# A change to a kernel

A Trainium2 kernel in Tile for eight cores. Each change is traced through the code before it is run; then its result is given, and at the end why.

## The inputs

From the reference program:

~~~python
kernel_name = 'mk_adj_preln_d2_adj_r2_e70964'
_drawn_inputs = setup_float32
def setup_float32(seed: int=0):
    np.random.seed(seed)
    _w = jnp.asarray
    def _rec_inputs():
        import jax
        import jax.numpy as jnp
        _gk = jax.random.key(0)
        x = -0.0005207 + 1.001 * jax.random.normal(jax.random.fold_in(_gk, 1), (4096, 128), jnp.float32)
        _a = jax.random.bernoulli(jax.random.fold_in(_gk, 2), 0.00195312, (4096, 4096))
        _a = jnp.logical_or(_a, jnp.swapaxes(_a, -1, -2))
        _a = jnp.logical_or(_a, jnp.eye(4096, dtype=bool))
        _af = _a.astype(jnp.float32)
        _af = _af * jax.random.uniform(jax.random.fold_in(_gk, 3), (4096, 4096), jnp.float32, 0.05, 2.05)
        adj = _af
        return (x, adj)
    x, adj = _rec_inputs()
    def _L0_gnn_setup():
        import jax, jax.numpy as jnp
        import numpy as np
        N = 4096
        D = 128
        CUTOFF = 1.0
        MU = 1.0
        SIGMA = 0.5
        def sensitivity(r, mu, sigma):
            return jnp.exp(-(1.0 / r - 1.0 / mu) ** 2 / (2.0 * sigma * sigma))
        key = jax.random.key(0)
        k_z, k_d, k_w = jax.random.split(key, 3)
        z = jax.random.normal(k_z, (N, D), dtype=jnp.float32)
        dist_matrix = jax.random.uniform(k_d, (N, N), dtype=jnp.float32) * 2.0 + 0.05
        W = jax.random.normal(k_w, (D, D), dtype=jnp.float32)
        B = jnp.zeros((D,), dtype=jnp.float32)
        return {'z': z, 'dist_matrix': dist_matrix, 'W': W, 'B': B}
    _L0_gnn_all = _L0_gnn_setup()
    _L0_gnn_in = {k: v for k, v in _L0_gnn_all.items() if k in ('W', 'B')}
    del _L0_gnn_all
    def _L1_gnn_setup():
        import jax, jax.numpy as jnp
        import numpy as np
        N = 4096
        D_IN = 128
        D_OUT = 128
        key = jax.random.key(0)
        k1, k2, k3 = jax.random.split(key, 3)
        x = jax.random.normal(k1, (N, D_IN), dtype=jnp.float32)
        adj = jax.random.uniform(k2, (N, N), dtype=jnp.float32)
        W = jax.random.normal(k3, (D_OUT, D_IN), dtype=jnp.float32) * (1.0 / np.sqrt(D_IN))
        return {'x': x, 'adj': adj, 'W': W}
    _L1_gnn_all = _L1_gnn_setup()
    _L1_gnn_in = {k: v for k, v in _L1_gnn_all.items() if k in ('W',)}
    del _L1_gnn_all
    return {'x': x, 'adj': adj, 'L0_gnn_W': _L0_gnn_in['W'], 'L0_gnn_B': _L0_gnn_in['B'], 'L1_gnn_W': _L1_gnn_in['W']}
def setup_float32(seed=0):
    import zlib
    import numpy as np
    out = dict(_drawn_inputs(seed))
    spreads = {'L0_gnn_B': (0.0, 0.435)}
    factors = {}
    for name, (base, spread) in spreads.items():
        noise = np.random.default_rng([zlib.crc32(name.encode()), seed]).standard_normal(out[name].shape)
        drawn = base * np.exp(spread * noise) if base else spread * noise
        out[name] = jnp.asarray(drawn.astype(out[name].dtype))
    for name, factor in factors.items():
        out[name] = (out[name] * factor).astype(out[name].dtype)
    return out
def setup_inputs():
    return {k: jnp.asarray(v).astype(jnp.bfloat16) for k, v in setup_float32(0).items()}
~~~

## The kernel

This version passes the check below.

~~~python
import math
from contextlib import ExitStack
import concourse.bass as bass
from concourse import mybir
from concourse.libnrt import get_dma_mask_from_physical, logical_to_physical_core_id
BF = mybir.dt.bfloat16
F16 = mybir.dt.float16
F32 = mybir.dt.float32
I16 = mybir.dt.int16
U16 = mybir.dt.uint16
AF = mybir.ActivationFunctionType
OP = mybir.AluOpType
ET = mybir.EngineType
ALL = [list(range(8))]
CH = 4
NCH = 8
W = CH * 512
EPS = 1e-5
GSCALE = math.sqrt(math.pi) / 2.0
ONE = 0x3F80
LOW = 0x3E00
PIECES = ((0, 1), (2, 3))
EARLY = (1, 1, 1)
PAIRS = (0, 1)
ORDER = """
    heat:T heat:T d0:V heat:T heat:T a0:V heat:T stats:V heat:T p0:G heat:T d1:V deg1:T rs:A a1:V
    heat:T ln0:A hn:V heat:T p1:G deg2:T ex0:A d2:V a2:V deg0:T hT:A ia01:G p2:V ln1:A hm:T d3:V
    deg3:T ia00:V ex1:A a3:V heat:T q2:G sq0:A d4:V deg4:T ia11_0:G ia10_0:V a4:V heat:T heat:T p3:V
    ln2:A p4:G eg0:A d5:V deg5:T a5:V heat:T q3:V heat:T p5:G q4:V ex2:A d6:V deg6:T msg:A a6:V
    ln3:A heat:T ln4:A heat:T p6:V q5:G ex3:A deg7:T d7:V ex4:A q6:V ip3_0:G ln5:A a7:V heat:T ln6:A
    heat:T p7:V rdy:G ex5:A heat:T heat:T ex6:A q7:V heat:T ip2_0:V ln7:A ip6_1:G ia31_0:V arrive:D
    heat:T dsb:V ex7:A heat:T ia30_0:V ip6_0:G dct:T ia20_0:V ia11_1:V ia21_0:V g1_0:A ia61_0:G
    ia60_0:V ip5_1:V ip4_0:V ip7_0:V g23_0:A ip4_1:G m1_0:T ia40_0:V ia71_0:V m0:T ia70_0:V ia41_0:G
    ip5_0:V ia10_1:V g67_0:A ip2_1:V m23_0:T ia50_0:G ia51_0:V ip3_1:V ia41_1:V heat:T ia61_1:V
    ia21_1:G dcc:V g45_0:A ip7_1:V m67_0:T ia20_1:V diag:G ia60_1:V ia31_1:V heat:T ia51_1:V
    ia30_1:V ia71_1:G g1_1:A m45_0:T ia50_1:V xT:V g23_1:A dinv:G heat:T xa:V ia70_1:V xm:T heat:T
    ia40_1:G xb:V heat:T g67_1:A vm:T m1_1:T xt:V xp:G m23_1:T xz:V g45_1:A m67_1:T o:T m45_1:T
"""
def input_shard_spec():
    rows = ("core_a", "core_b", "hbm")
    return {"x": (rows, None), "adj": (rows, None)}
def kernel(tc, ins, outs):
    nc = tc.nc
    x, adj, w0, b0, w1 = (ins[k] for k in ("x", "adj", "L0_gnn_W", "L0_gnn_B", "L1_gnn_W"))
    out = outs[0]
    V, S, G, T = nc.vector, nc.scalar, nc.gpsimd, nc.tensor
    with (
        tc.sbuf_pool(name="sb", bufs=1) as sb,
        tc.sbuf_pool(name="wk", bufs=2) as wk,
        tc.psum_pool(name="pa", bufs=1) as pa,
        tc.psum_pool(name="pm", bufs=2) as pm,
        tc.psum_pool(name="pl", bufs=1) as pl,
        tc.manual_schedule(engines={ET.Activation, ET.DVE, ET.PE, ET.Pool, ET.SP}),
        ExitStack() as stack,
    ):
        msg_all = sb.tile([128, 8, 4, 128], BF, name="msg_all")
        z_all = [sb.tile([128, 8, 128], BF, name=f"z_all{b}") for b in range(4)]
        o_all = [sb.tile([128, 8, len(g), 128], BF, name=f"o_all{q}") for q, g in enumerate(PIECES)]
        shared = [msg_all[:]] + [z[:] for z in z_all] + [o[:] for o in o_all]
        xn = sb.tile([128, 4, 128], BF, name="xn")
        at_all = sb.tile([128, NCH * W + 512], BF, name="at_all")
        at = [at_all[:, c * W:(c + 1) * W].rearrange("p (k i) -> p k i", k=CH) for c in range(NCH)]
        w0s = sb.tile([128, 128], BF, name="w0s")
        w1s = sb.tile([128, 128], BF, name="w1s")
        b0s = sb.tile([1, 128], BF, name="b0s")
        S.dma_start(out=xn[:], in_=x[:, :].rearrange("(b p) d -> p b d", p=128))
        S.preload_act_table_set("natural_log_exp_and_others")
        flips = []
        for c in range(NCH):
            flips.append(nc.sync.dma_start_transpose(out=at[c], in_=adj[:, c * 512:(c + 1) * 512]))
            if c == 4:
                nc.sync.dma_start(out=w0s[:], in_=w0[:, :])
                nc.sync.dma_start(out=b0s[:], in_=b0[:].rearrange("(o d) -> o d", o=1))
        nc.sync.dma_start(out=w1s[:], in_=w1[:, :])
        pid = G.partition_id()
        ident = sb.tile([128, 128], BF, name="ident")
        G.memset(ident[:], 1.0)
        G.affine_select(out=ident[:], in_=ident[:], compare_op=OP.is_equal, fill=0.0, base=0, pattern=[[-1, 128]], channel_multiplier=1)
        ident32 = sb.tile([128, 128], F32, name="ident32")
        G.tensor_copy(ident32[:], ident[:])
        cmat = sb.tile([128, 128], BF, name="cmat")
        V.memset(cmat[:], 0.0)
        ones = sb.tile([128, 128], BF, name="ones")
        V.memset(ones[:], 1.0)
        mean_bf = sb.tile([128, 1], BF, name="mean_bf")
        V.memset(mean_bf[:], 1.0 / 128)
        mean_f = sb.tile([128, 1], F32, name="mean_f")
        V.memset(mean_f[:], 1.0 / 128)
        bias = sb.tile([128, 4], F32, name="bias")
        V.memset(bias[:, 0:1], -math.sqrt(2.0))
        V.memset(bias[:, 1:2], -1.0)
        V.memset(bias[:, 2:3], -math.log(GSCALE))
        V.memset(bias[:, 3:4], -2.0 - math.log(GSCALE))
        half = sb.tile([128, 4], F32, name="half")
        V.memset(half[:], -0.5)
        st = sb.tile([128, 4, 6], F32, name="st")
        mv = sb.tile([128, 4, 2], F32, name="mv")
        rs = sb.tile([128, 4], F32, name="rs")
        hn = sb.tile([128, 4, 128], BF, name="hn")
        hT = sb.tile([128, 4, 128], BF, name="hT")
        msg = sb.tile([128, 4, 128], BF, name="msg")
        xT = sb.tile([128, 512], BF, name="xT")
        w1T = sb.tile([128, 128], BF, name="w1T")
        dsb = sb.tile([128, 512], F32, name="dsb")
        dc = sb.tile([128, 8], F32, name="dc")
        dinv = sb.tile([128, 4], F32, name="dinv")
        deg_ps = pa.tile([128, 512], F32, name="deg_ps", tag="deg")
        agg_ps = [pa.tile([128, 256], F32, name=f"agg_ps{h}", tag=f"agg{h}") for h in range(2)]
        p1s, p2s, lns, vs, ips = ({} for _ in range(5))
        aa = sb.tile([128, NCH, CH, 512], BF, name="aa")
        hps, mps, dcp = [], [], []
        link = {}
        heat = pl.tile([128, 512], F32, name="heat", tag="l2")
        def warm(n):
            for _ in range(n):
                T.matmul(heat[:], lhsT=ident[:], rhs=ident[:, None, :].broadcast_to([128, 4, 128]), start=True, stop=True)
        def evac(E, out, in_, relu=False):
            if E is S:
                S.activation(out=out, in_=in_, func=AF.Relu) if relu else S.copy(out, in_)
            elif relu:
                V.tensor_scalar(out=out, in0=in_, scalar1=0.0, scalar2=None, op0=OP.max)
            else:
                V.tensor_copy(out, in_)
        def exchange(dst, src, k, how):
            cc, sems = link["cc"], link["sems"]
            cc.remote_dma_broadcast_einops(dst[:], src, remote_sem=sems[k], repeat=how)
            cc.wait_inc(sems[k], 16, acquire=[dst[:]])
        warm(8)
        xps = []
        def t_stats(E):
            xps.append(pl.tile([128, 4, 128], BF, name="xps", tag="l0"))
            for b in range(4):
                T.transpose(xps[0][:, b, :], xn[:, b, :], ident[:])
            warm(2)
            for b in range(4):
                V.bn_stats(out=st[:, b, :], in_=xn[:, b, :])
            for b in range(4):
                V.bn_aggr(out=mv[:, b, :], in_=st[:, b, :])
            V.tensor_scalar(out=rs[:], in0=mv[:, :, 1], scalar1=EPS, scalar2=None, op0=OP.add)
        def t_rs(E):
            S.activation(out=rs[:], in_=rs[:], func=AF.Ln)
            S.activation(out=rs[:], in_=rs[:], func=AF.Exp, scale=-0.5)
        def t_hn(E):
            for b in range(4):
                V.tensor_scalar(out=hn[:, b, :], in0=xn[:, b, :], scalar1=mv[:, b, 0:1], scalar2=rs[:, b:b + 1], op0=OP.subtract, op1=OP.mult)
            V.tensor_scalar(out=cmat[:], in0=ident[:], scalar1=-1.0 / 128, scalar2=None, op0=OP.add)
            hps.append(pm.tile([128, 4, 128], BF, name="hps", tag="m"))
            for b in range(4):
                T.transpose(hps[0][:, b, :], hn[:, b, :], ident[:])
        def t_hT(E):
            evac(E, hT[:], hps[0][:], relu=True)
        def t_msg(E):
            evac(E, msg[:], mps[0][:])
        def t_xT(E):
            evac(E, xT[:], xps[0][:].rearrange("p b d -> p (b d)"))
        def t_rdy(E):
            cc = link["cc"] = stack.enter_context(tc.collective(replica_groups=ALL, shared_outs=shared, sems=9))
            link["sems"] = cc.sems
            for sig in cc.barrier_signals:
                for f in flips:
                    tc.add_manual_dep(sig, f.ins.name, mybir.DependencyInfo(mybir.DependencyClass.Sync, mybir.DependencyReason.DATA), reason="transposes first")
            exchange(msg_all, msg[:], 0, "R p b d -> S p R b d")
        def own(b):
            return slice(256 * (b // 2) + b % 2, 256 * (b // 2) + 256, 2)
        wpp = []
        def t_dsb(E):
            V.tensor_scalar(out=dsb[:], in0=deg_ps[:], scalar1=1.0, scalar2=None, op0=OP.add)
        def t_dct(E):
            wpp.append(pl.tile([128, 128], BF, name="wps", tag="l1"))
            T.transpose(wpp[0][:], w1s[:], ident[:])
            dcp.append(pm.tile([128, 8], F32, name="dc_ps", tag="m"))
            dc_ps = dcp[0]
            for b in range(4):
                T.matmul(dc_ps[:, b:b + 1], lhsT=dsb[:, b * 128:(b + 1) * 128], rhs=mean_f[:], start=True, stop=True)
            for b in range(4):
                T.matmul(dc_ps[:, 4 + b:5 + b], lhsT=dsb[:, own(b)], rhs=mean_f[:], start=True, stop=True)
        def t_dcc(E):
            V.tensor_copy(w1T[:], wpp[0][:])
            V.tensor_copy(dc[:], dcp[0][:])
        def t_hm(E):
            mps.append(pm.tile([128, 4, 128], F32, name="mps", tag="m"))
            for b in range(4):
                T.matmul(mps[0][:, b, :], lhsT=hT[:, b, :], rhs=w0s[:], start=True, stop=False)
                T.matmul(mps[0][:, b, :], lhsT=ones[0:1, :], rhs=b0s[:], start=False, stop=True)
        def t_d(E, c):
            d = aa[:, c]
            if E is S:
                S.activation(out=d.bitcast(I16), in_=at[c].bitcast(I16), func=AF.Copy, bias=-float(ONE))
            else:
                V.tensor_scalar(out=d.bitcast(I16), in0=at[c].bitcast(I16), scalar1=-ONE, scalar2=None, op0=OP.add)
        tally = []
        def t_deg(E, c):
            for k in range(CH):
                tally.append(k)
                T.matmul(deg_ps[:], lhsT=ones[:], rhs=at[c][:, k, :], start=len(tally) == 1, stop=len(tally) == CH * NCH)
        def t_a(E, c):
            a = aa[:, c]
            V.tensor_scalar(out=a.bitcast(U16), in0=a.bitcast(U16), scalar1=0x10000 + LOW - ONE, scalar2=ONE - 0x10000, op0=OP.max, op1=OP.add)
        def t_p(E, c):
            p1 = p1s[c] = wk.tile([128, 2, 512], F16, name="p1", bufs=8)
            E.tensor_tensor(out=p1[:], in0=aa[:, c, 0:2, :], in1=aa[:, c, 2:4, :], op=OP.mult)
        def t_q(E, c):
            p2 = p2s[c] = wk.tile([128, 512], F16, name="p2", bufs=8)
            E.tensor_tensor(out=p2[:], in0=p1s[c][:, 0, :], in1=p1s[c][:, 1, :], op=OP.mult)
        def t_ln(E, c):
            if c in PAIRS:
                ln = lns[c] = wk.tile([128, 2, 512], F32, name="lnp", bufs=1)
                S.activation(out=ln[:], in_=p1s[c][:], func=AF.Ln)
            else:
                ln = lns[c] = wk.tile([128, 512], F32, name="ln", bufs=2)
                S.activation(out=ln[:], in_=p2s[c][:], func=AF.Ln)
        def t_ex(E, c):
            if c in PAIRS:
                v = ips[c] = wk.tile([128, 2, 512], F16, name="ip", bufs=8)
            else:
                v = vs[c] = wk.tile([128, 512], F16, name="v", bufs=8)
            S.activation(out=v[:], in_=lns[c][:], func=AF.Exp, scale=-1.0)
        def cols(h):
            return slice(0, 512) if h is None else slice(256 * h, 256 * h + 256)
        def size(h):
            return 512 if h is None else 256
        def t_ip(E, c, h=None):
            if c not in ips:
                ips[c] = wk.tile([128, 2, 512], F16, name="ip", bufs=8)
            i = cols(h)
            E.tensor_tensor(out=ips[c][:, :, i], in0=vs[c][:, None, i].broadcast_to([128, 2, size(h)]), in1=p1s[c][:, :, i], op=OP.mult)
        def t_ia(E, c, t, h=None):
            i = cols(h)
            a = aa[:, c, (t if c in PAIRS else 1 - t)::2, i]
            E.tensor_tensor(out=a.bitcast(F16), in0=ips[c][:, t, None, i].broadcast_to([128, 2, size(h)]), in1=a, op=OP.mult)
        def t_g(E, cs, h=None):
            g = aa[:, cs[0]:cs[-1] + 1:max(1, cs[-1] - cs[0]), :, cols(h)]
            S.activation(out=g, in_=g.bitcast(F16), func=AF.Derivative_Erf, scale=math.sqrt(2.0), bias=bias[:, 0:1])
        def t_sq(E, c):
            u = aa[:, c].bitcast(F16)
            if E is S:
                S.activation(out=u, in_=u, func=AF.Square, bias=bias[:, 1:2])
            else:
                V.tensor_scalar(out=u, in0=u, scalar1=-1.0, scalar2=None, op0=OP.add)
                V.tensor_tensor(out=u, in0=u, in1=u, op=OP.mult)
        def t_eg(E, c):
            S.activation(out=aa[:, c], in_=aa[:, c].bitcast(F16), func=AF.Exp, scale=-2.0, bias=bias[:, 2:3])
        count = [0, 0]
        def gather(cs, h):
            for e in (0, 1) if h is None else (h,):
                for c in cs:
                    for k in range(CH):
                        count[e] += 1
                        T.matmul(agg_ps[e][:], lhsT=msg_all[:, c, (k + 2) % CH, :], rhs=aa[:, c, k, cols(e)], start=count[e] == 1, stop=count[e] == CH * NCH)
        x1b = sb.tile([128, 512], BF, name="x1b")
        xcb = sb.tile([128, 256], BF, name="xcb")
        sq1 = sb.tile([128, 512], BF, name="sq1")
        h1 = sb.tile([128, 512], BF, name="h1")
        tt = [sb.tile([128, 2], F32, name=f"t{q}") for q in range(2)]
        ss = [sb.tile([128, 2], F32, name=f"s{q}") for q in range(2)]
        z = [sb.tile([128, 128], BF, name=f"z{b}") for b in range(4)]
        xc = {}
        def chain_a(q):
            i = cols(q)
            V.scalar_tensor_tensor(out=x1b[:, i], in0=agg_ps[q][:], scalar=GSCALE, in1=xT[:, i], op0=OP.mult, op1=OP.add)
        def chain_m(q):
            i = cols(q)
            for j in range(1 + q):
                xc[q, j] = pm.tile([128, 256], F32, name=f"xc{q}{j}", tag="m")
                T.matmul(xc[q, j][:], lhsT=cmat[:], rhs=x1b[:, i], start=True, stop=True)
        def chain_b(q):
            i = cols(q)
            if q == 0:
                V.tensor_copy(xcb[:], xc[0, 0][:])
                V.tensor_tensor(out=sq1[:, i], in0=xcb[:], in1=xcb[:], op=OP.mult)
                V.tensor_scalar(out=h1[:, i], in0=xcb[:], scalar1=0.0, scalar2=None, op0=OP.max)
            else:
                S.activation(out=sq1[:, i], in_=xc[1, 0][:], func=AF.Square)
                V.tensor_scalar(out=h1[:, i], in0=xc[1, 1][:], scalar1=0.0, scalar2=None, op0=OP.max)
        zps, vps = {}, {}
        def chain_v(q, between=lambda: None):
            var_ps = vps[q] = pm.tile([128, 2], F32, name=f"var{q}", tag="m")
            z_ps = zps[q] = pm.tile([128, 2, 128], F32, name=f"zp{q}", tag="m")
            for b in range(2):
                T.matmul(var_ps[:, b:b + 1], lhsT=sq1[:, 256 * q + 128 * b:256 * q + 128 * b + 128], rhs=mean_bf[:], start=True, stop=True)
            between()
            for b in range(2):
                T.matmul(z_ps[:, b, :], lhsT=h1[:, 256 * q + 128 * b:256 * q + 128 * b + 128], rhs=w1T[:], start=True, stop=True)
        def chain_c(q):
            V.scalar_tensor_tensor(out=tt[q][:], in0=vps[q][:], scalar=EPS, in1=dc[:, 2 * q:2 * q + 2], op0=OP.add, op1=OP.mult)
        def chain_d(q):
            if q == 0:
                G.tensor_tensor(out=ss[q][:], in0=tt[q][:], in1=half[:, 0:2], op=OP.pow)
            else:
                S.activation(out=tt[q][:], in_=tt[q][:], func=AF.Ln)
                S.activation(out=ss[q][:], in_=tt[q][:], func=AF.Exp, scale=-0.5)
        def chain_e(q):
            for j in range(2):
                b = 2 * q + j
                V.tensor_scalar(out=z[b][:], in0=zps[q][:, j, :], scalar1=ss[q][:, j:j + 1], scalar2=None, op0=OP.mult)
                exchange(z_all[b], z[b][:], 1 + b, "R p d -> S p R d")
        x1n = []
        def residual(q):
            if q == 0:
                x1n.append(pa.tile([128, 4, 128], BF, name="x1n", tag="deg"))
            for b in (2 * q, 2 * q + 1):
                T.transpose(x1n[0][:, b, :], x1b[:, own(b)], ident[:])
        def t_diag(E):
            diag = at_all[:, bass.ds(pid * W, W + 512)].rearrange("p (k i) -> p k i", k=CH)[:, :, 0:128]
            G.tensor_tensor(out=diag, in0=diag, in1=ident[:, None, :].broadcast_to([128, CH, 128]), op=OP.add)
        def t_dinv(E):
            G.tensor_tensor(out=dinv[:], in0=dc[:, 4:8], in1=half[:], op=OP.pow)
        o_ps = []
        blocks = [(k, b) for k in (0, 1) for b in range(4)] + [(k, b) for g in ((0, 1), (2, 3)) for k in (2, 3) for b in g]
        def spread(n):
            if not o_ps:
                o_ps.extend(pl.tile([128, 128], F32, name=f"o_ps{b}", tag=f"l{b}") for b in range(3))
                o_ps.append(pa.tile([128, 128], F32, name="o_ps3", tag="agg0"))
            for _ in range(n):
                k, b = blocks.pop(0)
                for c in range(8):
                    T.matmul(o_ps[b][:], lhsT=at[c][:, k, own(b)], rhs=z_all[k][:, c, :], start=(k == 0 and c == 0), stop=(k == 3 and c == 7))
        plain = {
            "stats": t_stats, "rs": t_rs, "hn": t_hn, "hT": t_hT, "msg": t_msg, "xT": t_xT, "rdy": t_rdy,
            "dsb": t_dsb, "dcc": t_dcc, "diag": t_diag, "dinv": t_dinv,
            "dct": t_dct, "hm": t_hm, "arrive": lambda E: None,
            "xm": lambda E: chain_m(0), "vm": lambda E: chain_v(0), "xa": lambda E: chain_a(0), "xb": lambda E: chain_b(0), "xt": lambda E: chain_c(0),
            "xp": lambda E: chain_d(0), "xz": lambda E: (chain_e(0), residual(0)),
        }
        chunked = {"d": t_d, "deg": t_deg, "a": t_a, "p": t_p, "q": t_q, "ln": t_ln, "ex": t_ex, "sq": t_sq, "eg": t_eg}
        for word in ORDER.split():
            name, eng = word.split(":")
            E = {"V": V, "A": S, "G": G, "T": T, "D": None}[eng]
            body, _, tail = name.partition("_")
            kind = body.rstrip("0123456789")
            num = [int(ch) for ch in body[len(kind):]]
            h = int(tail) if tail else None
            if kind == "heat":
                warm(1)
            elif kind == "o":
                spread(1)
            elif kind == "m":
                gather(num, h)
            elif kind in plain:
                plain[kind](E)
            elif kind == "ia":
                t_ia(E, *num, h)
            elif kind == "ip":
                t_ip(E, *num, h)
            elif kind == "g":
                t_g(E, num, h)
            else:
                chunked[kind](E, *num)
        S.preload_act_table_set("natural_log_exp_and_others")
        chain_a(1)
        spread(EARLY[0])
        chain_m(1)
        chain_b(1)
        spread(EARLY[1])
        chain_v(1, lambda: spread(EARLY[2]))
        chain_c(1)
        chain_d(1)
        chain_e(1)
        spread(len(blocks) - 8)
        residual(1)
        spread(8)
        where = {b: (q, j) for q, g in enumerate(PIECES) for j, b in enumerate(g)}
        for b in range(4):
            rl = wk.tile([128, 128], F32, name="rl")
            S.activation(out=rl[:], in_=o_ps[b][:], func=AF.Relu, scale=dinv[:, b:b + 1])
            q, j = where[b]
            V.tensor_tensor(out=o_all[q][:, 0, j], in0=rl[:], in1=x1n[0][:, b, :], op=OP.add)
        orow = out[:, :].rearrange("(r g p b) d -> g p r b d", r=8, g=2, b=2)
        cc, sems = link["cc"], link["sems"]
        for arm in tc.SwitchCoreId([ET.Pool, ET.SP], n=256):
            base = arm.logical - arm.logical % 8
            phys = [logical_to_physical_core_id(base + r, arm.node_id_4) for r in range(8)]
            me = arm.logical % 8
            for k in range(4) if me else ():
                q, j = where[k]
                slot = 5 + 2 * q + me // 4
                cc.remote_dma(
                    o_all[q][:, me, j],
                    o_all[q][:, 0, j],
                    remote_sem=sems[slot],
                    pid=phys[0] % 8,
                    routing_id=arm.pa.rid,
                    dma_engine_mask=get_dma_mask_from_physical(phys[me], phys[0]),
                )
            if me == 0:
                count = [get_dma_mask_from_physical(p, phys[0]).bit_count() for p in phys]
                for q in range(2):
                    for k, ranks in enumerate((slice(0, 4), slice(4, 8))):
                        cc.wait_inc(sems[5 + 2 * q + k], 2 * sum(count[max(1, 4 * k):4 * k + 4]), acquire=[o_all[q][:, ranks]])
                        nc.sync.dma_start(out=orow[q][:, ranks], in_=o_all[q][:, ranks])
~~~

## The check

Each version is built for the chip and then run in the instruction-level simulator with its race detector on. The run must end, and the outputs must be finite and agree with the reference within bounds. A version can fail by a data race, a semaphore race, a deadlock, NaN or inf, wrong values, a read of memory that it has not written, or a refusal by the build. The simulator fills memory that was never written with NaN and refuses most reads of bytes that still belong to an earlier tile. Tile gives a tile its slot at its first write; tiles of one tag take their slots in the order in which the code first writes them, while other ready work may be reordered; a deadlock over slots is found when the kernel is built. The race detector takes semaphore waits and drains, with what follows from them, as order. Queue order serves between TensorE's matmuls and transposes, except in the row-tile case below; on another engine it does not order a compute instruction's write after an earlier compute instruction's read, whatever the distance. It also counts as data races, when nothing orders them, two engines on one PSUM bank and 32-partition quadrant, reads included; two matmuls from different row tiles of one tiling mode into one bank and quadrant; and two Pool instructions in which different Q7 cores both read or both write the same 16 partitions, the cores being counted from each operand's start partition. A wait on an engine's compute instruction covers its earlier compute instructions. Most reads of SBUF or PSUM bytes last written under another tensor's name are refused, padding included.

## Change 1, to the kernel above

~~~diff
--- before.py
+++ after.py
@@ -23,18 +23,19 @@
 EARLY = (1, 1, 1)
 PAIRS = (0, 1)
 ORDER = """
-    heat:T heat:T d0:V heat:T heat:T a0:V heat:T stats:V heat:T p0:G heat:T d1:V deg1:T rs:A a1:V
-    heat:T ln0:A hn:V heat:T p1:G deg2:T ex0:A d2:V a2:V deg0:T hT:A ia01:G p2:V ln1:A hm:T d3:V
-    deg3:T ia00:V ex1:A a3:V heat:T q2:G sq0:A d4:V deg4:T ia11_0:G ia10_0:V a4:V heat:T heat:T p3:V
-    ln2:A p4:G eg0:A d5:V deg5:T a5:V heat:T q3:V heat:T p5:G q4:V ex2:A d6:V deg6:T msg:A a6:V
-    ln3:A heat:T ln4:A heat:T p6:V q5:G ex3:A deg7:T d7:V ex4:A q6:V ip3_0:G ln5:A a7:V heat:T ln6:A
-    heat:T p7:V rdy:G ex5:A heat:T heat:T ex6:A q7:V heat:T ip2_0:V ln7:A ip6_1:G ia31_0:V arrive:D
-    heat:T dsb:V ex7:A heat:T ia30_0:V ip6_0:G dct:T ia20_0:V ia11_1:V ia21_0:V g1_0:A ia61_0:G
-    ia60_0:V ip5_1:V ip4_0:V ip7_0:V g23_0:A ip4_1:G m1_0:T ia40_0:V ia71_0:V m0:T ia70_0:V ia41_0:G
-    ip5_0:V ia10_1:V g67_0:A ip2_1:V m23_0:T ia50_0:G ia51_0:V ip3_1:V ia41_1:V heat:T ia61_1:V
-    ia21_1:G dcc:V g45_0:A ip7_1:V m67_0:T ia20_1:V diag:G ia60_1:V ia31_1:V heat:T ia51_1:V
-    ia30_1:V ia71_1:G g1_1:A m45_0:T ia50_1:V xT:V g23_1:A dinv:G heat:T xa:V ia70_1:V xm:T heat:T
-    ia40_1:G xb:V heat:T g67_1:A vm:T m1_1:T xt:V xp:G m23_1:T xz:V g45_1:A m67_1:T o:T m45_1:T
+    heat:T heat:T d0:V heat:T heat:T a0:V heat:T stats:V heat:T p0:G heat:T deg1:T d1:V rs:A a1:V
+    heat:T ln0:A hn:V heat:T p1:G heat:T ex0:A d2:V heat:T heat:T a2:V heat:T hT:A ia01:V heat:T
+    p2:G ln1:A deg3:T d3:V ia00:V ex1:A deg0:T a3:V sq0:A p3:G d4:V deg4:T a4:V hm:T q2:V heat:T
+    p4:V eg0:A q3:G deg5:T d5:V a5:V q4:G heat:T ln2:A heat:T p5:V heat:T ln3:A d6:V q5:G heat:T
+    ex3:A heat:T a6:V ln4:A heat:T ia11_0:G p6:V heat:T ln5:A deg7:T ex2:A d7:V q6:G ex5:A a7:V
+    deg2:T ex4:A ip3_0:G p7:V ln6:A deg6:T ex6:A q7:V ip4_0:G ip2_0:V ln7:A msg:V heat:T ex7:A
+    heat:T ia10_0:V rdy:G ia31_0:V heat:T ia21_0:V heat:T ip5_0:V heat:T dsb:V ia30_0:G arrive:D
+    g1_0:A ia20_0:V dct:T ia51_0:V ia40_0:G ip7_0:V g23_0:A ip2_1:V ia41_0:V ip6_0:G ia50_0:V
+    ip4_1:V heat:T ia10_1:V g45_0:A ia71_0:V ia20_1:G m23_0:T dcc:V ia70_0:V ip3_1:V ip6_1:G m1_0:T
+    ip7_1:V ia61_0:V ia41_1:V g7_0:A m45_0:T ia60_0:V ia70_1:G ia40_1:V ia30_1:V g6_0:A m7_0:T
+    ia71_1:V ia31_1:G ip5_1:V m0:T ia21_1:V g7_1:A ia11_1:V ia60_1:G xT:V m6_0:T g23_1:A heat:T xa:V
+    ia51_1:G ia50_1:V xm:T m7_1:T xb:V heat:T g45_1:A ia61_1:V vm:T m23_1:T xt:V xp:G diag:G xz:V
+    heat:T g1_1:A m45_1:T dinv:G g6_1:A m1_1:T m6_1:T
 """
 def input_shard_spec():
     rows = ("core_a", "core_b", "hbm")
~~~

### Trace

1. The diff has one hunk, the string `ORDER`.
   - It re-sequences the words on all engines. Tags touched through them include `ln` (2 slots), `lnp` (1), `ip`, `v`, `p1`, `p2` (8 each), `m` (2 PSUM), and `l0`, `l1`, `l2`, `agg0`.
   - `g67_0` and `g67_1` become `g7_0`, `g6_0`, `g7_1`, `g6_1`. The `m67` words become `m7` and `m6`.
   - The word `o:T` goes, so one early `spread(1)` is gone.
   - Engines change, for example `ia01:V`, `msg:V`, `p2:G`, `ia00:V` and `q2:V`.
   - No tile call, `bufs` value or semaphore line is altered.

2. Does dropping `o:T` break the block count? `blocks` holds 4 + 4 + 4 + 4 + ... taken exactly: 2 × 4 = 8 in the first list, then 2 groups × 2 k × 2 b = 8, so 16. `EARLY` now takes 3 and leaves 13. `spread(len(blocks) - 8)` takes 5 and `spread(8)` takes the last 8. The sum is 16, so `blocks.pop(0)` never meets an empty list. `o_ps` is now created in `spread(EARLY[0])`, after `chain_a(1)`.

3. Are the slots for `o_ps` free at that point? `l0` held `xps`, last read by `xT:V`. `l1` held `wps`, last read by `dcc:V`. `l2` held `heat`, whose last `warm` is the `heat:T` before `g1_1:A`. `agg0` held `agg_ps[0]`, last read by `xa:V`. All four precede the first `spread`, so a later creation is easier than before.

4. Gather counts. For half 0 the T words are `m23_0 m1_0 m45_0 m7_0 m0 m6_0`, which is 2+1+2+1+1+1 = 8 chunks, 32 matmuls. `stop` falls in `m6_0`, and `xa:V` comes after. For half 1 they are `m0 m7_1 m23_1 m45_1 m1_1 m6_1`, also 8 chunks, with `stop` in `m6_1`, before `chain_a(1)`. `m0` starts bank agg1 and is the first there.

5. The single-chunk `g7_0`: `num` is [7], the step is `max(1, 0)` = 1, and the slice is 7:8. The operand is [128, 1, 4, 256] on SBUF, legal for `S.activation`.

6. Is each product written before its reader?
   - `g1_0` follows `ia11_0` and `ia10_0`.
   - `g23_0` follows `ia31_0`, `ia21_0`, `ia30_0` and `ia20_0`.
   - `g45_0` follows `ia51_0`, `ia40_0`, `ia41_0` and `ia50_0`.
   - `g7_0` follows `ia71_0` and `ia70_0`; `g6_0` follows `ia61_0` and `ia60_0`.
   - For half 1, `g7_1` follows `ia70_1` and `ia71_1`, `g23_1` follows `ia31_1` and `ia21_1`, `g45_1` follows `ia51_1` and `ia50_1`, `g1_1` follows `ia11_1`, and `g6_1` follows `ia61_1` and `ia60_1`.
   - Each `ip` word precedes its `ia` words, and `sq0` follows `ia01` and `ia00`.

   No unwritten read is found here.

7. Degree sum. The order is deg 1, 3, 0, 4, 5, 7, 2, 6: 8 × 4 = 32 matmuls. `start` is at tally 1 and `stop` at 32, and `dsb:V` follows. `diag:G` follows every `deg` and `d` word and precedes every `spread`, which reads `at`. Its range for pid 7 ends at 8W + 512, the width of `at_all`.

8. Tag `m`, two slots, in order: `hps`, `mps`, `dc_ps`, `xc00`, `var0`, `zp0`. `dc_ps` needs `hT:A` done, `xc00` needs `msg:V` done, `var0` needs `dcc:V` done and `zp0` needs `xb:V` done. Each reader stands earlier in the string than the new writer. `msg:V` is a copy from PSUM on the Vector engine, which can read PSUM as the Trainium skill's PSUM page states. GpSimd receives no PSUM operand: its words are `p`, `q`, `ip`, `ia`, `rdy`, `xp`, `diag` and `dinv`, all on SBUF.

9. Tags `p1`, `p2`, `ip`, `v`: at most 8 tiles of each are made (p1 8, p2 6, ip 8, v 6), so none has to wait for a slot.

10. Tag `lnp`, one slot: `ln0`, `ex0`, `ln1`, `ex1`. Each `ex` frees the slot before the next `ln`, so this closes.

11. Tag `ln`, two slots: `ln = lns[c] = wk.tile([128, 512], F32, name="ln", bufs=2)`. The tile is written by `ln` and last read by `S.activation(out=v[:], in_=lns[c][:], func=AF.Exp, scale=-1.0)` in `ex`. Both run on the Activation engine. The new sequence of A words from `eg0` is:
   `ln2, ln3, ex3, ln4, ln5, ex2, ex5, ex4, ln6, ex6, ln7, ex7`.
   In the passing string its `ln` and `ex` words from `ln2` were `ln2, ex2, ln3, ln4, ex3, ex4, ln5, ln6, ex5, ex6, ln7, ex7`, where live tiles never exceed two.

12. Running the new sequence by hand:
   - `ln2` takes slot 0; live tiles {2}.
   - `ln3` takes slot 1; live {2, 3}.
   - `ex3` reads tile 3 and releases it; live {2}.
   - `ln4` takes slot 1; live {2, 4}.
   - `ln5` needs a slot. Tile 2 still waits for `ex2` and tile 4 for `ex4`, so both slots are held.

   If slots rotate strictly, `ln4` would already want slot 0, held by tile 2, and the stall comes one word sooner.

13. Can `ex2` go ahead to free the slot? `ex2` is ready: its input is written, and `v` has 8 slots. But the whole body stands under `tc.manual_schedule(engines={ET.Activation, ET.DVE, ET.PE, ET.Pool, ET.SP})`, which names Activation. The program order of that engine therefore puts `ex2` behind `ln5`. `ln5` waits for the release of tile 2 or tile 4, and those releases wait for `ex2` or `ex4`, both queued after `ln5`. The Trainium skill's ScalarE queue is strict FIFO, so nothing at run time could lift `ex2` over it either. The cycle has no other exit: no other engine reads `lns`.

14. Could the two tile calls in `t_ln` sharing the variable `ln` give more slots? The names differ, `lnp` and `ln`, and chunks 2 to 7 carry `bufs=2`. Both calls already share one pool, `wk`, and the tag `ln` still has the same two slots. Three live tiles are needed, so the count does not close.

15. Remaining place: `rdy:G` comes after `msg:V`, and `m23_0`, the first read of `msg_all`, comes after `exchange` with its `wait_inc`. `rdy` still adds dependencies on all `flips`. No second fault shows.

16. Weighing: the slot cycle at `ln5` depends on no timing and is met while the kernel is being scheduled, before any data moves. The data reads, gather counts and PSUM tags all close. The only way past it would be a scheduler that lifts `ex2` or `ex4` over `ln5` despite the manual order. The forecast is a deadlock over the two `ln` slots, found at build.

Verdict before the run: it deadlocks (chance of passing: 5 in 100).

### Result

The version deadlocked.

~~~text
concourse.bass_interp.DeadlockException: Deadlock detected!
Tile ln_331 (needed by I-332, InstActivation from kernel.py::212) is waiting for a slot of tag 'ln' (without tag= or offset=, a tile's tag is its name) of pool 'wk' (bufs=2); all of that tag's slots are held by ln_308, ln_324.
If the tiles on a line above must be live at the same time, raise bufs= for their tag or give some of them another tag.
Core 0, ins I-338, InstActivation from kernel.py::218 deadlocked waiting for instruction I-332, InstActivation from kernel.py::212 to start in instruction I-338
Core 0, ins I-343, InstActivation from kernel.py::218 deadlocked waiting for instruction I-332, InstActivation from kernel.py::212 to complete in instruction I-343
Core 0, ins I-343, InstActivation from kernel.py::218 deadlocked waiting for instruction I-338, InstActivation from kernel.py::218 to start in instruction I-343
Core 0, ins I-350, InstActivation from kernel.py::218 deadlocked waiting for instruction I-343, InstActivation from kernel.py::218 to start in instruction I-350
Core 0, ins I-356, InstActivation from kernel.py::212 deadlocked waiting for instruction I-332, InstActivation from kernel.py::212 to start in instruction I-356
Core 0, ins I-356, InstActivation from kernel.py::212 deadlocked waiting for instruction I-350, InstActivation from kernel.py::218 to start in instruction I-356
Core 0, ins I-366, InstTensorTensor from kernel.py::227 deadlocked waiting for instruction I-350, InstActivation from kernel.py::218 to complete in instruction I-366
Core 0, ins I-368, InstTensorTensor from kernel.py::227 deadlocked waiting for instruction
~~~

## Trying a fix

Step 12 found it: `ln_331`, needed by I-332, is the tile of `ln5`; `ln_308` and `ln_324` are those of `ln2` and `ln4`. I-338 is `ex2`, queued behind I-332. The new order needs a third `ln` slot; adding it keeps that order whole.

~~~diff
--- before.py
+++ after.py
@@ -209,5 +209,5 @@
                 S.activation(out=ln[:], in_=p1s[c][:], func=AF.Ln)
             else:
-                ln = lns[c] = wk.tile([128, 512], F32, name="ln", bufs=2)
+                ln = lns[c] = wk.tile([128, 512], F32, name="ln", bufs=3)
                 S.activation(out=ln[:], in_=p2s[c][:], func=AF.Ln)
         def t_ex(E, c):
~~~

With three slots the live tiles run {2}, {2, 3}, {2}, {2, 4}, {2, 4, 5}, then fall as `ex2`, `ex5` and `ex4` read them, so `ln5` starts. The slot adds 2 KiB per partition to roughly 165 KiB, under the usable 208 KiB. The other tags close in the new order, and every `ip`, `ia` and `g` word follows its inputs. What remains is a race or a value fault that the deadlock hid, which seems unlikely. Chance of passing: 88 in 100.

The patched version passed the check.

The run confirms that three `ln` slots let the whole new order be scheduled, and that no race or wrong value lay behind the deadlock in the simulator; the patched version was not run on a chip. The patch cures the fault for the check, keeps all of change 1 and adds no order. It gives up 2 KiB per partition. The forecast's "roughly 165 KiB" is nearer 160 KiB before that slot. No other tag needs mending.

## Why change 1 failed

The rule comes from the code and the message: three tiles of one tag live at once, two slots, and program order kept on the engine by `tc.manual_schedule`. The queue cannot pass a write that waits for a slot whose releasing reads stand behind it.

The old `ORDER` protected the same lines: `ex2` came before `ln3`, and no more than two `ln` tiles were ever live.

On a chip. The build stops while the instructions are being ordered, so no program exists and nothing reaches a chip.

The trace in hindsight. Steps 11 to 13 decided it, and the message confirms `ln5` as the stalled tile. Step 1 is false in one point: it lists "`ia00:V`" among words whose engine changes, but `ia00` was already on V in the old `ORDER`; `ia01`, `msg`, `p2` and `q2` do change. The result settles the doubt in step 12: the stall came at `ln5`, so slots did not rotate strictly. Step 14's count of three live tiles stands, and the patched version, with exactly three slots, passed. That pass also bears out step 15, which saw no second fault.

To carry over. When a manually scheduled instruction order is rearranged, walk each engine's words in turn and count, tag by tag, the tiles written but not yet last read; a count above `bufs` is a deadlock when the reads that would release a slot all stand behind the waiting write on its engine, or depend on work that does.
